# A change to a kernel

A Trainium2 kernel in raw Bass. Each change is traced through the code before it is run; then its result is given, and at the end why.

## The inputs

From the reference program:

~~~python
kernel_name = 'mk_rec_standalone_d1_rec_r8_ae1014'
_drawn_inputs = setup_inputs
def setup_inputs(seed: int=0):
    np.random.seed(seed)
    _w = jnp.asarray
    def _rec_inputs():
        import jax
        import jax.numpy as jnp
        _rk = jax.random.key(seed)
        r_x0 = -0.000520686 + 1.00062 * jax.random.normal(jax.random.fold_in(_rk, 1), (2048, 32, 32), jnp.float32)
        return r_x0
    r_x0 = _rec_inputs()
    def _L0_rec_setup():
        import jax, jax.numpy as jnp
        import numpy as np
        B, M, D = (256, 32, 32)
        H1, H2 = (128, 64)
        def _cin_layer(x0, x, kernel):
            m = x0.shape[1]
            h_prev = x.shape[1]
            W = kernel.reshape(m, h_prev, kernel.shape[1])
            return jnp.einsum('bmd,bhd,mho->bod', x0, x, W)
        key = jax.random.key(seed)
        ks = jax.random.split(key, 5)
        x0 = jax.random.normal(ks[0], (B, M, D), dtype=jnp.float32)
        k1 = jax.random.normal(ks[1], (M * M, M), dtype=jnp.float32) * 0.05
        k2 = jax.random.normal(ks[2], (M * M, H1), dtype=jnp.float32) * 0.05
        k3 = jax.random.normal(ks[3], (M * H1, H2), dtype=jnp.float32) * 0.05
        kf = jax.random.normal(ks[4], (M + H1 + H2, 1), dtype=jnp.float32) * 0.05
        return {'x0': x0, 'k1': k1, 'k2': k2, 'k3': k3, 'kf': kf}
    _L0_rec_all = _L0_rec_setup()
    _L0_rec_in = {k: v for k, v in _L0_rec_all.items() if k in ('k1', 'k2', 'k3', 'kf')}
    del _L0_rec_all
    return {'r_x0': r_x0, 'L0_rec_k1': _L0_rec_in['k1'], 'L0_rec_k2': _L0_rec_in['k2'], 'L0_rec_k3': _L0_rec_in['k3'], 'L0_rec_kf': _L0_rec_in['kf']}
def setup_inputs(seed=0):
    import zlib
    import numpy as np
    out = dict(_drawn_inputs(seed))
    spreads = {}
    factors = {}
    for name, (base, spread) in spreads.items():
        noise = np.random.default_rng([zlib.crc32(name.encode()), seed]).standard_normal(out[name].shape)
        drawn = base * np.exp(spread * noise) if base else spread * noise
        out[name] = jnp.asarray(drawn.astype(out[name].dtype))
    for name, factor in factors.items():
        out[name] = (out[name] * factor).astype(out[name].dtype)
    return out
~~~

## The kernel

This version passes the check below. Lines that stand in the diff are not repeated here, as marked.

~~~python
from contextlib import ExitStack
import numpy as np
import concourse.bass as bass
from concourse import mybir
F32 = mybir.dt.float32
BF16 = mybir.dt.bfloat16
ALU = mybir.AluOpType
ACT = mybir.ActivationFunctionType
AX = mybir.AxisListType
B, M, D = 2048, 32, 32
H1, H2 = 128, 64
G = M
Q = 4
P = Q * M
BLOCK = 4096
BLOCKS = B * D // BLOCK
CHUNK = 512
HALF = BLOCK // 2
PAIRS = HALF // CHUNK
PAIR = 2 * CHUNK
QUARTER = BLOCK // Q
BCH = CHUNK // D
PARTS = 3
WRAP = 2 * M
ZERO, A, B_, C = (0, 0), (9, 2), (6, 6), (7, 8)
ROWS = M + A[0] + A[1] * (Q - 1)
UV, UW, VW, WW = range(4)
TILES = 4
FIRST = {UV: (ZERO, A), UW: (ZERO, B_), VW: (A, C), WW: (B_, C)}
SECOND = {UW: (ZERO, C), VW: (A, B_)}
HALFWAY = slice((Q - 1) * M, P)
def index(pair, q, i):
    return tuple((i + first + step * q) % M for first, step in pair)
def rows_of_tables():
    orders = [[index(FIRST[t], q, i) for q in range(Q) for i in range(M)] for t in range(TILES)]
    rows = [[a * M + c for a, c in o] for o in orders] + [[c * M + a for a, c in o] for o in orders]
    return np.array(rows + [[(p % M) * (M + 1) for p in range(P)]])
def selections():
    pick = np.zeros((M, PARTS, Q, M), np.float32)
    fold = np.zeros((Q, M, 2, M), np.float32)
    home, fix = {}, np.zeros((P, 2, 2, P), np.float32)
    for q in range(Q):
        for i in range(M):
            for m in index((B_, C), q, i):
                pick[m, :, q, i] += 1
                fold[q, i, :, m] += 1
            for n, t in enumerate((UV, WW)):
                home[frozenset(index(FIRST[t], q, i))] = (n, q * M + i)
    for source, t in enumerate((UW, VW)):
        for q in range(Q):
            for i in range(M):
                n, row = home[frozenset(index(SECOND[t], q, i))]
                fix[q * M + i, n, source, row] += 1
    return (pick.reshape(PARTS * M, P),
            np.concatenate([fix.reshape(P, 4 * P), fold.reshape(P, 2 * M)], axis=1))
def wait(engine, semaphore, value):
    if not isinstance(value, int) or value > 0:
        engine.wait_ge(semaphore, value)
def cin_kernel(nc, x_blk, k1g, k2t, k3t, kf, pick, fixes, out, t_tab):
    with ExitStack() as ctx:
        def sb(name, shape, dt=F32):
            return ctx.enter_context(nc.sbuf_tensor(name, shape, dt))
        def pb(name, shape):
            return ctx.enter_context(nc.psum_tensor(name, shape, F32))
        def sem(name):
            return ctx.enter_context(nc.semaphore(name))
        r0 = [sb(f"r0_{u}", [P, BLOCK]) for u in range(2)]
        r1 = [sb(f"r1_{u}", [P, BLOCK]) for u in range(2)]
        x4 = [sb(f"x4_{u}", [P, QUARTER]) for u in range(2)]
        split = [sb(f"split_{u}", [P, PARTS, QUARTER], BF16) for u in range(2)]
        xs = [sb(f"xs_{u}", [M * PARTS, BLOCK], BF16) for u in range(2)]
        low = [sb(f"low_{u}", [P, QUARTER]) for u in range(2)]
        feat = [sb(f"feat_{u}", [P, HALF]) for u in range(2)]
# ... lines 74 to 83 stand in the diff
        tl = sb("tl", [P, TILES, G])
        tr = sb("tr", [P, TILES, G])
        td = sb("td", [P, G])
        w = sb("w", [P, TILES, 2 * G])
        wf = sb("wf", [P, 4 * G])
        kf1 = sb("kf1", [P, 1])
        pick32 = sb("pick32", [M * PARTS, P])
        picks = sb("picks", [M * PARTS, P], BF16)
        fixs = sb("fixs", [P, 4 * P + 2 * M])
        ones = sb("ones", [3 * M, 1])
        tree = sb("tree", [3 * M, PAIRS * BCH, D // 2])
        sums = sb("sums", [3 * M, BLOCKS * PAIRS * BCH])
        result = sb("result", [1, BLOCKS, 2, PAIRS * BCH])
        rot = [pb(f"rot_{p}", [P, PAIR]) for p in range(2)]
        acc = [pb(f"acc_{p}", [P, CHUNK]) for p in range(2)]
        logit = [pb(f"logit_{h}", [P, CHUNK]) for h in range(2)]
        fixes_ps = logit
        fold_ps = logit[0][0:2 * M, 2 * G:4 * G]
# ... lines 102 to 115 stand in the diff
            sem(n) for n in ("high_ready", "low_ready", "mid_ready", "split_ready"))
        rot_ready = sem("rot_ready")
        xs_free = sem("xs_free")
        squares_ready = sem("squares_ready")
        products_ready = sem("products_ready")
        feat_ready = sem("feat_ready")
        acc_ready = sem("acc_ready")
        y_ready = sem("y_ready")
        xy_ready = sem("xy_ready")
        level = sem("level")
        sums_ready = sem("sums_ready")
        last_sums, logits_ready, result_ready = sem("last_sums"), sem("logits_ready"), sem("result_ready")
        LEVELS = 4
        block = ctx.enter_context(nc.Block())
        def x_rows(s, offset, pattern):
            return bass.AP(tensor=x_blk.tensor, offset=s * (ROWS * BLOCK) + offset, ap=pattern)
        def table(left, right, quadrants=Q):
            (a, da), (c, dc) = left, right
            return bass.AP(tensor=t_tab.tensor, offset=(a * WRAP + c) * G,
                           ap=[[(da * WRAP + dc) * G, quadrants], [(WRAP + 1) * G, M], [1, G]])
        def part(r, j):
            return r[:].rearrange("q (half j c) -> q half j c", half=2, c=CHUNK)[:, :, j, :]
# ... lines 138 to 157 stand in the diff
            def load_x4(s, u):
                sp.dma_start(x4[u][:], x_rows(s, 0, [[QUARTER, Q], [BLOCK, M], [1, QUARTER]])
                             ).then_inc(x4_in[u], 16)
            def place_parts(u):
# ... lines 162 to 211 stand in the diff
            sp.dma_start(flat_out[:, 0:most], flat[:, 0:most]).then_inc(stored, 16)
            sp.wait_ge(result_ready, 6)
            sp.dma_start(flat_out[:, most:], flat[:, most:]).then_inc(stored, 16)
# ... lines 215 to 226 stand in the diff
                nc.scalar.activation(split[u][:, 1, :], low[u][:], ACT.Copy).then_inc(mid_ready, 1)
            act.wait_ge(x4_in[0], 16)
# ... lines 229 to 236 stand in the diff
            act.wait_ge(ts_ready, 4)
            whole = t_tab.rearrange("p m g -> p (m g)")
# ... lines 239 to 244 stand in the diff
                for half in range(2):
                    y = slice((2 * half + 1) * M, (2 * half + 2) * M)
                    x1 = slice(2 * half * M, (2 * half + 1) * M)
                    nc.scalar.activation(ysh[p][x1, :], acc[p][y, :], ACT.Identity, bias=kf1[y, :]
                                         ).then_inc(y_ready, 1)
            def step(it):
                for u in range(2):
                    k = 2 * it + u
                    for j in range(PAIRS):
                        g = PAIRS * k + j
                        p = j % 2
                        act.wait_ge(rot_ready, g + 1)
                        wait(act, acc_ready, g - 1)
# ... lines 258 to 274 stand in the diff
                            if j == 2:
                                act.wait_ge(low_ready, k + 3)
                                mid(u)
            step(0)
            with act.Fori(1, BLOCKS // 2 - 1) as it:
                step(it)
            step(BLOCKS // 2 - 1)
            for g in range(PAIRS * BLOCKS - 2, PAIRS * BLOCKS):
                shift_y(g, g % 2)
        @block.gpsimd
        def _(pool):
            def split_low(u, n):
                pool.wait_ge(high_ready, n)
                nc.gpsimd.tensor_tensor(low[u][:], x4[u][:], split[u][:, 0, :], ALU.subtract).then_inc(low_ready, 1)
# ... lines 289 to 295 stand in the diff
            pool.dma_start(td[0:2 * M, :], bass.AP(tensor=t_tab.tensor, offset=0, ap=[[0, 2], [(WRAP + 1) * G, M], [1, G]])
                           ).then_inc(td_in, 16)
            pool.dma_start(td[2 * M:, :], bass.AP(tensor=t_tab.tensor, offset=2 * M * WRAP * G,
                                                  ap=[[0, 2], [G, M], [1, G]])).then_inc(td_in, 16)
            split_low(1, 2)
            def sum_over_d(k, u):
                pool.wait_ge(xy_ready, PAIRS * k + PAIRS)
                src = xy[u][:].rearrange("p (b d) -> p b d", d=D)
                width = D // 2
                for n in range(LEVELS):
                    nc.gpsimd.tensor_tensor(tree[:, :, 0:width], src[:, :, 0:width], src[:, :, width:2 * width],
                                            ALU.add).then_inc(level, 1)
                    pool.wait_ge(level, LEVELS * k + n + 1)
                    src, width = tree, width // 2
                nc.gpsimd.tensor_tensor(sums[:, bass.ds(k * (PAIRS * BCH), PAIRS * BCH)], tree[:, :, 0], tree[:, :, 1],
                                        ALU.add).then_inc(sums_ready, 1)
                pool.wait_ge(sums_ready, k + 1)
            def step(it):
                for u in range(2):
                    k = 2 * it + u
                    if not isinstance(k, int) or k + 2 < BLOCKS:
                        split_low(u, k + 3)
                    if not isinstance(k, int) or k >= 1:
                        sum_over_d(k - 1, (u + 1) % 2)
            step(0)
            with pool.Fori(1, BLOCKS // 2 - 1) as it:
                step(it)
# ... lines 323 to 344 stand in the diff
                wait(dve, acc_ready, g - 1)
                nc.vector.tensor_tensor(halves(prod[p][:, UV, :]), part(r0[u], j), part(r1[u], j), ALU.mult
                                        ).then_inc(products_ready, 1)
            def multiply_w(g, j, p, u):
                dve.wait_ge(squares_ready, g + 1)
                nc.vector.tensor_tensor(halves(prod[p][:, UW, :]), halves(rot[p][:]), part(r0[u], j), ALU.mult
                                        ).then_inc(products_ready, 1)
                nc.vector.tensor_tensor(halves(prod[p][:, VW, :]), halves(rot[p][:]), part(r1[u], j), ALU.mult
                                        ).then_inc(products_ready, 1)
            def multiply_xy(g, j, p, u):
                dve.wait_ge(y_ready, 2 * g + 2)
                nc.vector.tensor_tensor(xy[u][:, j * CHUNK:(j + 1) * CHUNK], acc[p][0:3 * M, :], ysh[p][:], ALU.mult
                                        ).then_inc(xy_ready, 1)
            def sum_last(j):
                g = PAIRS * (BLOCKS - 1) + j
                at = g * BCH
                dve.wait_ge(xy_ready, g + 1)
                nc.vector.tensor_reduce(sums[:, at:at + BCH],
                                        xy[1][:, j * CHUNK:(j + 1) * CHUNK].rearrange("p (b d) -> p b d", d=D),
                                        AX.X, ALU.add).then_inc(last_sums, 1)
            def copy_logits(n):
                s0, s1 = LOGIT_PARTS[n]
                row, at = logit_place(s0)
                dve.wait_ge(logits_ready, 2 * n + 2)
                for half in range(2):
                    nc.vector.tensor_copy(
# ... lines 371 to 425 stand in the diff
                            copy_logits(0)
            step(0)
            with dve.Fori(1, BLOCKS // 2 - 1) as it:
                step(it)
            step(BLOCKS // 2 - 1)
            for j in range(PAIRS - 2, PAIRS):
                multiply_xy(PAIRS * (BLOCKS - 1) + j, j, j % 2, (BLOCKS - 1) % 2)
                sum_last(j)
                copy_logits(j - 1)
        @block.tensor
        def _(pe):
            def chunks(j):
                return [slice(half * HALF + j * CHUNK, half * HALF + (j + 1) * CHUNK) for half in range(2)]
            def rotate(g, j, p, u, it):
                if j == 0:
                    pe.wait_ge(xs_in[u], 16 * Q * (it + 1))
                wait(pe, products_ready, 3 * (g - 2) + 3)
                for half, c in enumerate(chunks(j)):
                    mm = nc.tensor.matmul(rot[p][:, half * CHUNK:(half + 1) * CHUNK], picks[:], xs[u][:, c],
                                          start=True, stop=True)
                mm.then_inc(rot_ready, 1)
            def contract(g, k, j, p, u):
                wait(pe, xy_ready, g - 1)
                for t in (UW, VW, UV, WW):
                    if t == WW:
                        pe.wait_ge(squares_ready, g + 1)
                    else:
                        pe.wait_ge(products_ready, 3 * g + t + 1)
                    for half in range(2):
                        mm = nc.tensor.matmul(acc[p][2 * half * M:(2 * half + 2) * M, :], w[:, t, :],
                                              prod[p][:, t, half * CHUNK:(half + 1) * CHUNK],
                                              start=(t == UW), stop=False, skip_group_check=True)
                    if t == UW and j == PAIRS - 2:
                        mm.then_inc(xs_free, 1)
                    if t == VW and isinstance(g, int) and g == 0:
                        pe.wait_ge(fixed, 3)
                        nc.tensor.matmul(fold_ps, fixs[:, 4 * P:], w[:, WW, :], start=True, stop=True
                                         ).then_inc(fold_ready, 1)
                if isinstance(g, int) and g == 0:
                    pe.wait_ge(wf_ready, 6)
                if j == 0:
                    pe.wait_ge(feat_ready, k + 1)
                nc.tensor.matmul(acc[p][:], wf[:], feat[u][:, j * CHUNK:(j + 1) * CHUNK], start=False,
                                 stop=True, skip_group_check=True).then_inc(acc_ready, 1)
            def logits(n):
                s0, s1 = LOGIT_PARTS[n]
                row, at = logit_place(s0)
                for half in range(2):
                    rows = slice(2 * half * M, (2 * half + 1) * M)
# ... lines 475 to 481 stand in the diff
                nc.tensor.matmul(rot[0][0:M + 1, n * CHUNK:(n + 1) * CHUNK], vk[:], k2s[:, n * CHUNK:(n + 1) * CHUNK],
                                 start=True, stop=True).then_inc(t_ready, 1)
            pe.wait_ge(picks_ready, 1)
            pe.wait_ge(ts_ready, 4)
            rotate(0, 0, 0, 0, 0)
            rotate(1, 1, 1, 0, 0)
            pe.wait_ge(w_ready, 4)
            pe.wait_ge(fix_in, 16)
            for n in range(2):
                for source, t in enumerate((UW, VW)):
                    at = (2 * n + source) * P
                    mm = nc.tensor.matmul(fixes_ps[n][:, 0:2 * G], fixs[:, at:at + P], w[:, t, :],
                                          start=(source == 0), stop=(source == 1))
                mm.then_inc(fix_ready, 1)
            def step(it):
                for u in range(2):
                    k = 2 * it + u
                    for j in range(PAIRS):
                        g = PAIRS * k + j
                        nj, nu = (j + 1) % PAIRS, (u + (j + 1) // PAIRS) % 2
                        if not isinstance(g, int) or 0 < g and g + 1 < PAIRS * BLOCKS:
                            rotate(g + 1, nj, nj % 2, nu, it + (u + (j + 1) // PAIRS) // 2)
                        if isinstance(k, int) and k == BLOCKS - 1:
                            if j == 0:
                                pe.wait_ge(sums_ready, BLOCKS // 2)
                                logits(0)
                            if j == PAIRS - 1:
                                pe.wait_ge(sums_ready, BLOCKS - 1)
                                logits(1)
                        contract(g, k, j, j % 2, u)
            step(0)
            with pe.Fori(1, BLOCKS // 2 - 1) as it:
                step(it)
            step(BLOCKS // 2 - 1)
            pe.wait_ge(last_sums, PAIRS)
            logits(2)
def kernel(r_x0, L0_rec_k1, L0_rec_k2, L0_rec_k3, L0_rec_kf):
    import concourse.bacc as bacc
    from concourse.bass_utils import run_bass_kernel_spmd
    x = np.asarray(r_x0).transpose(1, 0, 2).reshape(M, BLOCKS, BLOCK).transpose(1, 0, 2)
    pick, fixes = selections()
    arrays = {
# ... lines 524 to 530 stand in the diff
    }
    nc = bacc.Bacc("TRN2", target_bir_lowering=False, num_devices=1)
    ins = [nc.dram_tensor(n, a.shape, mybir.dt.from_np(a.dtype), kind="ExternalInput").ap()
           for n, a in arrays.items()]
    out = nc.dram_tensor("logit", (B, 1), F32, kind="ExternalOutput").ap()
    t_tab = nc.dram_tensor("t_tab", (WRAP + 1, WRAP, G), F32, kind="Internal").ap()
    cin_kernel(nc, *ins, out, t_tab)
    return run_bass_kernel_spmd(nc, [arrays], core_ids=[0]).results[0]["logit"]
~~~

## The check

Each version is built for the chip and then run in the instruction-level simulator with its race detector on. The run must end, and the outputs must be finite and agree with the reference within bounds. A version can fail by a data race, a semaphore race, a deadlock, NaN or inf, wrong values, a read of memory that it has not written, or a refusal by the build. The simulator fills memory that was never written with NaN and refuses most reads of bytes that still belong to an earlier tile. The race detector takes semaphore waits and drains, with what follows from them, as order. Queue order serves between TensorE's matmuls and transposes, except in the row-tile case below; on another engine it does not order a compute instruction's write after an earlier compute instruction's read, whatever the distance. It also counts as data races, when nothing orders them, two engines on one PSUM bank and 32-partition quadrant, reads included; two matmuls from different row tiles of one tiling mode into one bank and quadrant; and two Pool instructions in which different Q7 cores both read or both write the same 16 partitions, the cores being counted from each operand's start partition. A wait on an engine's compute instruction covers its earlier compute instructions. Most reads of SBUF or PSUM bytes last written under another tensor's name are refused, padding included.

## Change 1, to the kernel above

~~~diff
--- before.py
+++ after.py
@@ -74,10 +74,9 @@
         xy = [sb(f"xy_{u}", [3 * M, PAIRS * CHUNK]) for u in range(2)]
         prod = [sb(f"prod_{p}", [P, TILES, PAIR]) for p in range(2)]
         ysh = [sb(f"ysh_{p}", [3 * M, CHUNK]) for p in range(2)]
-        k3s = r0[1][:, 0:M * H2].rearrange("h (m o) -> h m o", o=H2)
-        k3kf = r1[1][:, 0:M * H2].rearrange("h (m o) -> h m o", o=H2)
-        k2s = r1[1][:, M * H2:M * H2 + M * G]
-        kf3b = sb("kf3b", [H1, H2])
+        k3s = r0[1][:, 0:M // 2 * H1].rearrange("p (m h) -> p m h", h=H1)
+        k2s = r1[1][:, 0:M * G]
+        kf3 = sb("kf3", [2 * H2, 2])
         vk = sb("vk", [H1, M + 1])
         ts = sb("ts", [M + 1, 2, M * G])
         k1s = sb("k1s", [P, 2 * TILES + 1, G])
@@ -102,14 +101,16 @@
         kf3_in, k2_in, kf2_in, kf1_in = (sem(n) for n in ("kf3_in", "k2_in", "kf2_in", "kf1_in"))
         k3_in = [sem(f"k3_in{half}") for half in range(2)]
         pick_in, fix_in, k1_in = sem("pick_in"), sem("fix_in"), sem("k1_in")
-        first_in = [sem(f"first_in{j}") for j in range(PAIRS)]
-        t_out, t_in, t_last_in, td_in = (sem(n) for n in ("t_out", "t_in", "t_last_in", "td_in"))
+        pair_in = [sem(f"pair_in{j}") for j in range(PAIRS)]
+        t_out, t_first_in, t_in, t_last_in, td_in = (
+            sem(n) for n in ("t_out", "t_first_in", "t_in", "t_last_in", "td_in"))
         r_in = [sem(f"r_in{u}") for u in range(2)]
         x4_in = [sem(f"x4_in{u}") for u in range(2)]
         xs_in = [sem(f"xs_in{u}") for u in range(2)]
         feat_in = [sem(f"feat_in{u}") for u in range(2)]
         stored = sem("stored")
-        cleared, picks_ready, k3kf_ready, v_ready = sem("cleared"), sem("picks_ready"), sem("k3kf_ready"), sem("v_ready")
+        cleared, kf3_cleared, picks_ready = sem("cleared"), sem("kf3_cleared"), sem("picks_ready")
+        v_summed, v_ready = sem("v_summed"), sem("v_ready")
         t_ready, ts_ready, w_ready, fix_ready, fixed, fold_ready, wf_ready = (
             sem(n) for n in ("t_ready", "ts_ready", "w_ready", "fix_ready", "fixed", "fold_ready", "wf_ready"))
         high_ready, low_ready, mid_ready, split_ready = (
@@ -138,20 +139,18 @@
         LOGIT_PARTS = [(0, BLOCKS // 2), (BLOCKS // 2, BLOCKS - 1), (BLOCKS - 1, BLOCKS)]
         def logit_place(s):
             return M * (s // (BLOCKS // 2)), s % (BLOCKS // 2) * PAIRS * BCH
-        T_READS = 16 * (2 * TILES - 2)
-        POOL_T_READS = 16 * 2
-        V_HALVES = [slice(0, M // 2), slice(M // 2, M)]
+        K3_HALVES = [slice(0, M // 4), slice(M // 4, M // 2)]
         @block.sync
         def _(sp):
             def load_r(s, u):
                 sp.dma_start(r0[u][:], x_rows(s, 0, [[0, Q], [BLOCK, M], [1, BLOCK]])).then_inc(r_in[u], 16)
                 sp.dma_start(r1[u][:], x_rows(s, A[0] * BLOCK, [[A[1] * BLOCK, Q], [BLOCK, M], [1, BLOCK]])
                              ).then_inc(r_in[u], 16)
-            def load_first(j):
+            def load_pair(s, u, j):
                 for r, (first, step) in ((r0, ZERO), (r1, A)):
-                    sp.dma_start(part(r[0], j),
-                                 x_rows(0, first * BLOCK + j * CHUNK,
-                                        [[step * BLOCK, Q], [BLOCK, M], [HALF, 2], [1, CHUNK]])).then_inc(first_in[j], 16)
+                    sp.dma_start(part(r[u], j),
+                                 x_rows(s, first * BLOCK + j * CHUNK,
+                                        [[step * BLOCK, Q], [BLOCK, M], [HALF, 2], [1, CHUNK]])).then_inc(pair_in[j], 16)
             def load_feat(s, u):
                 sp.dma_start(feat[u][2 * M:, :], x_rows(s, 0, [[HALF, 2], [BLOCK, M], [1, HALF]])
                              ).then_inc(feat_in[u], 16)
@@ -162,50 +161,62 @@
                 for c in range(Q):
                     sp.dma_start(xs[u][:, c * QUARTER:(c + 1) * QUARTER], split[u][c * M:(c + 1) * M, :, :]
                                  ).then_inc(xs_in[u], 16)
-            sp.dma_start(kf3b[:], bass.AP(tensor=kf.tensor, offset=M + H1, ap=[[0, H1], [1, H2]])).then_inc(kf3_in, 16)
             for half in range(2):
-                sp.dma_start(k3s[:, V_HALVES[half], :], k3t[:, V_HALVES[half], :]).then_inc(k3_in[half], 16)
+                sp.dma_start(k3s[:, K3_HALVES[half], :], k3t[:, K3_HALVES[half], :]).then_inc(k3_in[half], 16)
+            sp.dma_start(k2s, k2t).then_inc(k2_in, 16)
             load_x4(0, 0)
-            sp.dma_start(k2s, k2t).then_inc(k2_in, 16)
-            load_x4(1, 1)
-            load_first(0)
-            load_first(1)
+            sp.dma_start(pick32[:], pick).then_inc(pick_in, 16)
+            load_pair(0, 0, 0)
+            sp.dma_start(k1s[:], k1g).then_inc(k1_in, 16)
+            sp.dma_start(fixs[:], fixes).then_inc(fix_in, 16)
+            load_pair(0, 0, 1)
             sp.wait_ge(split_ready, 1)
             sp.wait_ge(xs_free, 1)
             place_parts(0)
+            sp.wait_ge(t_out, 32)
+            for t in (UW, VW):
+                left, right = FIRST[t]
+                sp.dma_start(tl[:, t, :], table(left, right)).then_inc(t_first_in, 16)
+                sp.dma_start(tr[:, t, :], table(right, left)).then_inc(t_first_in, 16)
+            for t in (UV, WW):
+                sp.dma_start(tl[:, t, :], table(*FIRST[t])).then_inc(t_in, 16)
+            for half in range(2):
+                sp.dma_start(kf1[(2 * half + 1) * M:(2 * half + 2) * M, :], kf[0:M, :]).then_inc(kf1_in, 16)
             load_feat(0, 0)
-            sp.wait_ge(t_out, 32)
-            for t in (UW, VW, UV, WW):
-                left, right = FIRST[t]
-                sp.dma_start(tl[:, t, :], table(left, right)).then_inc(t_in, 16)
-                if t in (UW, VW):
-                    sp.dma_start(tr[:, t, :], table(right, left)).then_inc(t_in, 16)
+            load_x4(1, 1)
+            load_pair(0, 0, 2)
+            load_pair(0, 0, 3)
+            sp.wait_ge(t_ready, 2)
+            load_pair(1, 1, 0)
             load_x4(2, 0)
-            load_first(2)
-            load_first(3)
-            def step(it, blocks=BLOCKS):
+            load_pair(1, 1, 1)
+            sp.wait_ge(split_ready, 2)
+            sp.wait_ge(xs_free, 2)
+            place_parts(1)
+            load_feat(1, 1)
+            load_pair(1, 1, 2)
+            load_x4(3, 1)
+            load_pair(1, 1, 3)
+            def following(k, u):
+                inner = not isinstance(k, int)
+                nxt = (u + 1) % 2
+                if inner or k + 1 < BLOCKS:
+                    sp.wait_ge(split_ready, k + 2)
+                    sp.wait_ge(xs_free, k + 2)
+                    place_parts(nxt)
+                if inner or k + 3 < BLOCKS:
+                    load_x4(k + 3, nxt)
+                if inner or k + 1 < BLOCKS:
+                    sp.wait_ge(products_ready, 3 * PAIRS * k)
+                    load_r(k + 1, nxt)
+                    sp.wait_ge(acc_ready, PAIRS * k)
+                    load_feat(k + 1, nxt)
+            following(1, 1)
+            with sp.Fori(1, BLOCKS // 2 - 2) as it:
                 for u in range(2):
-                    k = 2 * it + u
-                    nxt = (u + 1) % 2
-                    inner = not isinstance(k, int)
-                    if inner or k + 1 < blocks:
-                        sp.wait_ge(split_ready, k + 2)
-                        sp.wait_ge(xs_free, k + 2)
-                        place_parts(nxt)
-                    if inner or k + 3 < blocks:
-                        load_x4(k + 3, nxt)
-                    if inner or k + 1 < blocks:
-                        if not inner and k == 0:
-                            sp.wait_ge(t_ready, 2)
-                        wait(sp, products_ready, 3 * PAIRS * k)
-                        load_r(k + 1, nxt)
-                        wait(sp, acc_ready, PAIRS * k)
-                        load_feat(k + 1, nxt)
-            step(0)
-            with sp.Fori(1, BLOCKS // 2 - 2) as it:
-                step(it)
-            step(BLOCKS // 2 - 2)
-            step(BLOCKS // 2 - 1)
+                    following(2 * it + u, u)
+            for k in range(BLOCKS - 4, BLOCKS):
+                following(k, k % 2)
             flat_out, flat = out.rearrange("b one -> one b"), result[:].rearrange("one s h n -> one (s h n)")
             most = (BLOCKS - 1) * 2 * PAIRS * BCH
             sp.wait_ge(result_ready, 4)
@@ -215,12 +226,10 @@
             sp.wait_ge(stored, 32)
         @block.scalar
         def _(act):
+            act.wait_ge(kf3_cleared, 1)
+            for half in range(2):
+                act.dma_start(kf3[half * H2:(half + 1) * H2, half:half + 1], kf[M + H1:, :]).then_inc(kf3_in, 16)
             act.dma_start(vk[:, M:M + 1], kf[M:M + H1, :]).then_inc(kf2_in, 16)
-            act.dma_start(pick32[:], pick).then_inc(pick_in, 16)
-            act.dma_start(fixs[:], fixes).then_inc(fix_in, 16)
-            act.dma_start(k1s[:], k1g).then_inc(k1_in, 16)
-            for half in range(2):
-                act.dma_start(kf1[(2 * half + 1) * M:(2 * half + 2) * M, :], kf[0:M, :]).then_inc(kf1_in, 16)
             def high(u):
                 nc.scalar.activation(split[u][:, 0, :], x4[u][:], ACT.Copy).then_inc(high_ready, 1)
             def mid(u):
@@ -229,8 +238,6 @@
             high(0)
             act.wait_ge(low_ready, 1)
             mid(0)
-            act.wait_ge(x4_in[1], 16)
-            high(1)
             act.wait_ge(t_ready, 2)
             for copy in range(2):
                 nc.scalar.copy(ts[:, copy, CHUNK:], rot[0][0:M + 1, CHUNK:]).then_inc(ts_ready, 1)
@@ -239,6 +246,9 @@
             both = ts[:].rearrange("p copy n -> p (copy n)")
             act.dma_start(whole[0:M, :], both[0:M, :]).then_inc(t_out, 16)
             act.dma_start(whole[M:2 * M + 1, :], both).then_inc(t_out, 16)
+            def square_x(it, u):
+                act.wait_ge(feat_in[u], 16 * it + 16)
+                nc.scalar.activation(feat[u][0:2 * M, :], feat[u][2 * M:, :], ACT.Square).then_inc(feat_ready, 1)
             def shift_y(g, p):
                 act.wait_ge(acc_ready, g + 1)
                 wait(act, xy_ready, g - 1)
@@ -258,17 +268,26 @@
                         nc.scalar.activation(prod[p][:, WW, :], rot[p][:], ACT.Square).then_inc(squares_ready, 1)
                         if not isinstance(g, int) or g >= 2:
                             shift_y(g - 2, p)
-                        early = isinstance(k, int) and k == 0
-                        if early and j == 1:
-                            act.wait_ge(low_ready, 2)
-                            mid(1)
-                            act.wait_ge(kf1_in, 32)
-                        if j == (1 if early else 0):
-                            act.wait_ge(feat_in[u], 16 * it + 16)
-                            nc.scalar.activation(feat[u][0:2 * M, :], feat[u][2 * M:, :], ACT.Square
-                                                 ).then_inc(feat_ready, 1)
+                        if isinstance(k, int) and k == 0:
+                            if j == 1:
+                                act.wait_ge(x4_in[1], 16)
+                                high(1)
+                                square_x(it, u)
+                                act.wait_ge(low_ready, 2)
+                                mid(1)
+                                act.wait_ge(kf1_in, 32)
+                            if j == 3:
+                                act.wait_ge(x4_in[0], 32)
+                                act.wait_ge(xs_in[0], 16 * Q)
+                                high(0)
+                            continue
+                        if j == 0:
+                            square_x(it, u)
+                        if isinstance(k, int) and k == 1 and j == 0:
+                            act.wait_ge(low_ready, 3)
+                            mid(0)
                         if not isinstance(k, int) or k + 2 < BLOCKS:
-                            if j == (1 if early else 0):
+                            if j == 0:
                                 act.wait_ge(x4_in[u], 16 * it + 32)
                                 act.wait_ge(xs_in[u], 16 * Q * (it + 1))
                                 high(u)
@@ -289,7 +308,6 @@
                 pool.wait_ge(mid_ready, n)
                 nc.gpsimd.tensor_tensor(split[u][:, 2, :], low[u][:], split[u][:, 1, :], ALU.subtract
                                         ).then_inc(split_ready, 1)
-            split_low(0, 1)
             pool.wait_ge(t_out, 32)
             for t in (UV, WW):
                 pool.dma_start(tr[:, t, :], table(*FIRST[t][::-1])).then_inc(t_last_in, 16)
@@ -323,22 +341,23 @@
             step(BLOCKS // 2 - 1)
         @block.vector
         def _(dve):
+            nc.vector.memset(kf3[:], 0.0).then_inc(kf3_cleared, 1)
             nc.vector.memset(wf[:], 0.0).then_inc(cleared, 1)
             nc.vector.memset(ones[:], 1.0).then_inc(xs_free, 2)
             for p in range(2):
                 nc.vector.memset(ysh[p][M:2 * M, :], 0.0).then_inc(cleared, 1)
-            dve.wait_ge(kf3_in, 16)
-            for half, ms in enumerate(V_HALVES):
-                dve.wait_ge(k3_in[half], 16)
-                nc.vector.tensor_tensor(k3kf[:, ms, :], k3s[:, ms, :], kf3b[:].rearrange("h (one o) -> h one o", one=1)
-                                        .to_broadcast([H1, M // 2, H2]), ALU.mult).then_inc(k3kf_ready, 1)
-                dve.wait_ge(k3kf_ready, half + 1)
-                nc.vector.tensor_reduce(vk[:, ms], k3kf[:, ms, :], AX.X, ALU.add).then_inc(v_ready, 1)
-            dve.wait_ge(pick_in, 16)
-            nc.vector.tensor_copy(picks[:], pick32[:]).then_inc(picks_ready, 1)
+            dve.wait_ge(v_summed, 1)
+            nc.vector.tensor_copy(vk[:, 0:M].rearrange("h (half m) -> h m half", half=2),
+                                  acc[0][:, 0:M].rearrange("h (m half) -> h m half", half=2)).then_inc(v_ready, 1)
+            dve.wait_ge(high_ready, 1)
+            nc.vector.tensor_tensor(low[0][:], x4[0][:], split[0][:, 0, :], ALU.subtract).then_inc(low_ready, 1)
             dve.wait_ge(t_ready, 1)
             for copy in range(2):
                 nc.vector.tensor_copy(ts[:, copy, 0:CHUNK], rot[0][0:M + 1, 0:CHUNK]).then_inc(ts_ready, 1)
+            dve.wait_ge(mid_ready, 1)
+            nc.vector.tensor_tensor(split[0][:, 2, :], low[0][:], split[0][:, 1, :], ALU.subtract).then_inc(split_ready, 1)
+            dve.wait_ge(pick_in, 16)
+            nc.vector.tensor_copy(picks[:], pick32[:]).then_inc(picks_ready, 1)
             def halves(a):
                 return a.rearrange("q (half c) -> q half c", half=2)
             def multiply_uv(g, j, p, u):
@@ -371,55 +390,62 @@
                         result[:, s0:s1, half, :],
                         logit[half][row:row + 1, at:at + (s1 - s0) * PAIRS * BCH].rearrange(
                             "one (s n) -> one s n", n=PAIRS * BCH)).then_inc(result_ready, 1)
-            def weights():
-                dve.wait_ge(k1_in, 16)
-                nc.vector.tensor_tensor(w[:, :, 0:G], k1s[:, 0:TILES, :], k1s[:, TILES:2 * TILES, :], ALU.add
-                                        ).then_inc(w_ready, 1)
-                dve.wait_ge(t_in, T_READS)
-                dve.wait_ge(t_last_in, POOL_T_READS)
-                nc.vector.tensor_tensor(w[:, :, G:], tl[:], tr[:], ALU.add).then_inc(w_ready, 1)
-                dve.wait_ge(w_ready, 2)
-                nc.vector.tensor_copy(w[HALFWAY, VW, 0:G], k1s[HALFWAY, VW, :]).then_inc(w_ready, 1)
-                nc.vector.tensor_copy(w[HALFWAY, VW, G:], tl[HALFWAY, VW, :]).then_inc(w_ready, 1)
-                for n, t in enumerate((UV, WW)):
-                    dve.wait_ge(fix_ready, n + 1)
-                    nc.vector.tensor_tensor(w[:, t, :], w[:, t, :], fixes_ps[n][:, 0:2 * G], ALU.subtract
-                                            ).then_inc(fixed, 1)
-                dve.wait_ge(fixed, 2)
-                nc.vector.tensor_scalar(w[:, WW, :], w[:, WW, :], 0.5, None, ALU.mult).then_inc(fixed, 1)
-                dve.wait_ge(cleared, 1)
-                dve.wait_ge(td_in, 32)
-                for half in range(2):
-                    rows = slice((2 + half) * M, (3 + half) * M)
-                    nc.vector.tensor_copy(wf[rows, (2 * half + 1) * G:(2 * half + 2) * G], td[rows, :]
-                                          ).then_inc(wf_ready, 1)
-                dve.wait_ge(fold_ready, 1)
-                for half in range(2):
-                    rows = slice(half * M, (half + 1) * M)
-                    for n, given in enumerate((k1s[rows, 2 * TILES, :], td[rows, :])):
-                        nc.vector.tensor_tensor(wf[rows, (2 * half + n) * G:(2 * half + n + 1) * G], given,
-                                                fold_ps[rows, n * G:(n + 1) * G], ALU.subtract).then_inc(wf_ready, 1)
+            dve.wait_ge(pair_in[0], 32)
+            multiply_uv(0, 0, 0, 0)
+            dve.wait_ge(k1_in, 16)
+            nc.vector.tensor_tensor(w[:, :, 0:G], k1s[:, 0:TILES, :], k1s[:, TILES:2 * TILES, :], ALU.add
+                                    ).then_inc(w_ready, 1)
+            dve.wait_ge(w_ready, 1)
+            nc.vector.tensor_copy(w[HALFWAY, VW, 0:G], k1s[HALFWAY, VW, :]).then_inc(w_ready, 1)
+            dve.wait_ge(pair_in[1], 32)
+            multiply_uv(1, 1, 1, 0)
+            dve.wait_ge(t_first_in, 16 * 4)
+            nc.vector.tensor_tensor(w[:, UW:VW + 1, G:], tl[:, UW:VW + 1, :], tr[:, UW:VW + 1, :], ALU.add
+                                    ).then_inc(w_ready, 1)
+            dve.wait_ge(w_ready, 3)
+            nc.vector.tensor_copy(w[HALFWAY, VW, G:], tl[HALFWAY, VW, :]).then_inc(w_ready, 1)
+            multiply_w(0, 0, 0, 0)
+            dve.wait_ge(t_in, 16 * 2)
+            dve.wait_ge(t_last_in, 16 * 2)
+            for n, t in enumerate((UV, WW)):
+                nc.vector.tensor_tensor(w[:, t, G:], tl[:, t, :], tr[:, t, :], ALU.add).then_inc(w_ready, 1)
+            for n, t in enumerate((UV, WW)):
+                dve.wait_ge(w_ready, 5 + n)
+                dve.wait_ge(fix_ready, n + 1)
+                nc.vector.tensor_tensor(w[:, t, :], w[:, t, :], fixes_ps[n][:, 0:2 * G], ALU.subtract
+                                        ).then_inc(fixed, 1)
+            dve.wait_ge(fixed, 2)
+            nc.vector.tensor_scalar(w[:, WW, :], w[:, WW, :], 0.5, None, ALU.mult).then_inc(fixed, 1)
+            dve.wait_ge(cleared, 1)
+            dve.wait_ge(td_in, 32)
+            for half in range(2):
+                rows = slice((2 + half) * M, (3 + half) * M)
+                nc.vector.tensor_copy(wf[rows, (2 * half + 1) * G:(2 * half + 2) * G], td[rows, :]
+                                      ).then_inc(wf_ready, 1)
+            multiply_w(1, 1, 1, 0)
+            dve.wait_ge(fold_ready, 1)
+            for half in range(2):
+                rows = slice(half * M, (half + 1) * M)
+                for n, given in enumerate((k1s[rows, 2 * TILES, :], td[rows, :])):
+                    nc.vector.tensor_tensor(wf[rows, (2 * half + n) * G:(2 * half + n + 1) * G], given,
+                                            fold_ps[rows, n * G:(n + 1) * G], ALU.subtract).then_inc(wf_ready, 1)
             def step(it):
                 for u in range(2):
                     k = 2 * it + u
                     for j in range(PAIRS):
                         g = PAIRS * k + j
                         p = j % 2
-                        if not isinstance(g, int) or g != 1:
-                            if isinstance(k, int) and k == 0:
-                                dve.wait_ge(first_in[j], 32)
-                            elif j == 0:
-                                dve.wait_ge(r_in[u], 32 * it + 32 * u)
-                            multiply_uv(g, j, p, u)
+                        if isinstance(g, int) and g < 2:
+                            continue
+                        if isinstance(k, int) and k < 2:
+                            dve.wait_ge(pair_in[j], 32 * (k + 1))
+                        elif j == 0:
+                            dve.wait_ge(r_in[u], 32 * it)
+                        multiply_uv(g, j, p, u)
                         multiply_w(g, j, p, u)
-                        if isinstance(g, int) and g == 0:
-                            dve.wait_ge(first_in[1], 32)
-                            multiply_uv(1, 1, 1, 0)
-                            weights()
-                        if not isinstance(g, int) or g >= 2:
-                            if j == 2:
-                                wait(dve, sums_ready, k - 1)
-                            multiply_xy(g - 2, (j - 2) % PAIRS, p, u if j >= 2 else (u + 1) % 2)
+                        if j == 2:
+                            wait(dve, sums_ready, k - 1)
+                        multiply_xy(g - 2, (j - 2) % PAIRS, p, u if j >= 2 else (u + 1) % 2)
                         if isinstance(k, int) and k == BLOCKS - 1 and j >= 2:
                             sum_last(j - 2)
                         if isinstance(k, int) and k == BLOCKS - 1 and j == 2:
@@ -475,7 +501,13 @@
                     nc.tensor.matmul(logit[half][row:row + 1, at:at + (s1 - s0) * PAIRS * BCH], ones[rows, :],
                                      sums[rows, s0 * PAIRS * BCH:s1 * PAIRS * BCH], start=True, stop=True
                                      ).then_inc(logits_ready, 1)
-            pe.wait_ge(v_ready, 2)
+            pe.wait_ge(kf3_in, 32)
+            for half, ms in enumerate(K3_HALVES):
+                pe.wait_ge(k3_in[half], 16)
+                for m in range(ms.start, ms.stop):
+                    mm = nc.tensor.matmul(acc[0][:, 2 * m:2 * m + 2], k3s[:, m, :], kf3[:], start=True, stop=True)
+            mm.then_inc(v_summed, 1)
+            pe.wait_ge(v_ready, 1)
             pe.wait_ge(kf2_in, 16)
             pe.wait_ge(k2_in, 16)
             for n in range(2):
@@ -524,7 +556,8 @@
         "x_blk": np.ascontiguousarray(np.concatenate([x, x[:, :ROWS - M]], axis=1)),
         "k1g": np.ascontiguousarray(np.asarray(L0_rec_k1)[rows_of_tables()].transpose(1, 0, 2)),
         "k2t": np.ascontiguousarray(np.asarray(L0_rec_k2).T),
-        "k3t": np.ascontiguousarray(np.asarray(L0_rec_k3).reshape(M, H1, H2).transpose(1, 0, 2)),
+        "k3t": np.ascontiguousarray(np.asarray(L0_rec_k3).reshape(2, M // 2, H1, H2).transpose(0, 3, 1, 2)
+                                    ).reshape(2 * H2, M // 2, H1),
         "kf": np.ascontiguousarray(L0_rec_kf),
         "pick": pick,
         "fixes": fixes,
~~~

### Trace

1. The diff, in order.
 - Views: `k3s` moves to r0[1] columns 0:2048, `k2s` to r1[1] columns 0:1024; `kf3` [128,2] replaces `kf3b`.
 - Semaphores: `pair_in[j]` replaces `first_in[j]`; `t_first_in`, `kf3_cleared` and `v_summed` are new.
 - sync: startup loads reordered; `load_pair` serves blocks 0 and 1; the loop becomes `following`.
 - scalar: kf3 loads; `high(1)`, `mid(1)`, `high(0)` and `mid(0)` move; `square_x` is split out.
 - gpsimd: `split_low(0, 1)` goes; vector takes that work on low[0], split[0].
 - vector: kf3 memset, vk copied from acc[0], `weights()` inlined among products of g=0 and g=1.
 - tensor: 16 small matmuls into acc[0]; host `k3t` has a new layout.

2. Does the new v come out right? `k3t` row half*64+o, column m, h holds k3[half*16+m, h, o]. kf3 has kf in column `half` of rows 64*half to 64*half+63, zeros elsewhere. Matmul m gives acc[0] column 2m+half = v[h, half*16+m], and the copy puts it in vk column half*16+m. For m=0: columns 0 and 1 go to vk 0 and 16; for m=15: columns 30 and 31 go to vk 15 and 31. The values agree. Each matmul has `start=True` on its own two columns, so clearing written-bits loses no data.

3. Who writes kf3 first? The vector memset raises `kf3_cleared`; scalar waits 1 before both DMAs; PE waits `kf3_in` 32. PE waits `k3_in[half]` 16 for each k3 half. vector waits `v_summed` 1 before reading acc[0], and PE waits `v_ready` 1 before touching it again. PSUM reads by vector with fp32 output are legal. This closes.

4. Can `load_pair(1, 1, 0)` overwrite k3s or k2s early? It sits behind `sp.wait_ge(t_ready, 2)`, raised by the second k2 matmul; that covers the earlier PE matmuls reading k3s. Closed by that wait.

5. The split chain. `high_ready`: high(0)=1, high(1)=2 at k=0 j=1, high(0)=3 at j=3. `low_ready`: vector 1, pool `split_low(1, 2)` 2, `split_low(0, 3)` 3; mid(0) at k=1 waits 3. `split_ready`: vector 1, pool 2, 3. x4[0] is reloaded after `split_ready` 1 and `t_out` 32, which follow both readers. split[0] is rewritten only after `xs_in[0]` 64. Counts agree.

6. `w_ready` now: 1 for the low G columns, 2 the HALFWAY copy, 3 the UW/VW high columns, 4 their HALFWAY copy, 5 and 6 for UV and WW. PE's `pe.wait_ge(w_ready, 4)` precedes the fix matmuls, which read only w[:, UW] and w[:, VW]; complete at 4. The `fixed` subtractions wait 5 and 6. This is consistent.

7. Do the `products_ready` numbers still name the right products? Formerly vector ran uv(0)=1, w(0)=2,3, uv(1)=4, w(1)=5,6, matching PE's `3 * g + t + 1` for what each wait needs. The new order is:
 - `multiply_uv(0, 0, 0, 0)` gives 1.
 - `multiply_uv(1, 1, 1, 0)` gives 2.
 - `multiply_w(0, 0, 0, 0)` gives UW=3, VW=4.
 - `multiply_w(1, 1, 1, 0)` gives 5, 6.
 `contract` is unchanged. At g=0, t=UW=1 it waits `products_ready` 2, which uv(1) meets. The wait does not cover UW(0), whose increment is the third. Then t=VW waits 3, which UW(0) meets, while VW(0) is the fourth.

8. Does another PE wait cover UW(0)? Before `contract(0, ...)` PE waits `w_ready` 4 and `fix_in` 16. The fourth `w_ready` increment is the HALFWAY high copy, issued on vector just before `multiply_w(0, ...)`. At g=0 `wait(pe, xy_ready, g - 1)` emits nothing, no rotate is issued (`0 < g`), and `wf_ready` comes only at the end. `squares_ready` and `fixed` waits come after the UW matmuls. So PE reads prod[0][:, UW, :] from SBUF with nothing ordering it after the vector write. VW is the same: its `fixed` 3 wait stands after the VW matmuls.
 The timing is close too: after `w_ready` 4 PE has four 64-column matmuls, while vector has two 1024-element products with a PSUM operand.

9. The same shift at g=1: `rotate(2, ...)` waits `3 * (2 - 2) + 3` = 3, met by UW(0), and overwrites rot[0] while VW(0), the fourth, may still read it. But PE reaches it only after contract(0), which waits `fixed` 3 behind multiply_w(0) on vector; that one is covered. contract(1) waits 5 for UW and 6 for VW; counts 5 and 6 are exactly UW(1) and VW(1). UV(1) waits 4, covered. From g=2 on, uv=7, w=8,9 is the old numbering: a middle trip k=10, g=40 gives 121, 122, 123, and the last, g=63, gives 190, 191, 192. Only g=0 is broken.

10. `pair_in[0]`: block 0 raises it by 32, block 1 by another 32. Before issuing block 1's pair sync waits only `split_ready` 1, `xs_free` 1, `t_out` 32 and `t_ready` 2. vector's `dve.wait_ge(pair_in[0], 32)` comes after all its increments feeding those. So block 1's increments are not ordered after that wait, and on the DMA side two loads can share the semaphore in flight. The Trainium skill's DMA page warns that a shared count can then be filled by the later DMA. A semaphore race is therefore possible too. Its increments come behind four first-table reads, two more tables, kf1, feat, x4 and two block-0 pairs on the queue, so contract(0)'s read is likely reached earlier.

11. Weighing. Forecast: the race detector is expected to find PE's read of prod[0][:, UW, :] in contract(0) unordered with vector's write, a fault of every schedule. The same access could surface as a read of unwritten SBUF if PE gets there first, and the `pair_in` sharing as a semaphore race; both rank behind it.

Verdict before the run: it fails with a data race (chance of passing: 3 in 100).

### Result

The version failed with a data race.

~~~text
RaceCondition: Single-core race (core 0)
READ(prod_0) without proper synchronization with prior op WRITE(prod_0) which is DVE instruction #18, but this READ is only synchronized with DVE instructions through #17.
Prior Instruction I-662 : DVE TensorTensor wait:S[squares_ready]>=1 out=[dt.float32@prod_0_set+1024:[[4096, 128], [1, 1024]]] in=[dt.float32@rot_0_set:[[1024, 128], [1, 1024]], dt.float32@r0_0_set:[[4096, 128], [2048, 2], [1, 512]]] op=AluOpType.mult  update:S[products_ready]++1
Current Instruction I-992 :  PE Matmult wait:S[products_ready]>=2 out=[dt.float32@acc_0_set:[[512, 64], [1, 512]]] in=[dt.float32@prod_0_set+1024:[[4096, 128], [1, 512]], dt.float32@w_set+64:[[256, 128], [1, 64]]] start_tensor_calc=True stop_tensor_calc=False tile_size=(128, 64) tile_position=(0, 0) 
~~~

## Trying a fix

Steps 7 and 8 found it: I-992 waits `products_ready` 2, met by DVE instruction #17, while #18 (I-662) writes UW(0) as count 3. VW(0) is equally short by one. Step 10's shared `pair_in` is mended too.

~~~diff
--- before.py
+++ after.py
@@ -102,5 +102,5 @@
         k3_in = [sem(f"k3_in{half}") for half in range(2)]
         pick_in, fix_in, k1_in = sem("pick_in"), sem("fix_in"), sem("k1_in")
-        pair_in = [sem(f"pair_in{j}") for j in range(PAIRS)]
+        pair_in = [[sem(f"pair_in{u}_{j}") for j in range(PAIRS)] for u in range(2)]
         t_out, t_first_in, t_in, t_last_in, td_in = (
             sem(n) for n in ("t_out", "t_first_in", "t_in", "t_last_in", "td_in"))
@@ -151,5 +151,5 @@
                     sp.dma_start(part(r[u], j),
                                  x_rows(s, first * BLOCK + j * CHUNK,
-                                        [[step * BLOCK, Q], [BLOCK, M], [HALF, 2], [1, CHUNK]])).then_inc(pair_in[j], 16)
+                                        [[step * BLOCK, Q], [BLOCK, M], [HALF, 2], [1, CHUNK]])).then_inc(pair_in[u][j], 16)
             def load_feat(s, u):
                 sp.dma_start(feat[u][2 * M:, :], x_rows(s, 0, [[HALF, 2], [BLOCK, M], [1, HALF]])
@@ -391,5 +391,5 @@
                         logit[half][row:row + 1, at:at + (s1 - s0) * PAIRS * BCH].rearrange(
                             "one (s n) -> one s n", n=PAIRS * BCH)).then_inc(result_ready, 1)
-            dve.wait_ge(pair_in[0], 32)
+            dve.wait_ge(pair_in[0][0], 32)
             multiply_uv(0, 0, 0, 0)
             dve.wait_ge(k1_in, 16)
@@ -398,5 +398,5 @@
             dve.wait_ge(w_ready, 1)
             nc.vector.tensor_copy(w[HALFWAY, VW, 0:G], k1s[HALFWAY, VW, :]).then_inc(w_ready, 1)
-            dve.wait_ge(pair_in[1], 32)
+            dve.wait_ge(pair_in[0][1], 32)
             multiply_uv(1, 1, 1, 0)
             dve.wait_ge(t_first_in, 16 * 4)
@@ -439,5 +439,5 @@
                             continue
                         if isinstance(k, int) and k < 2:
-                            dve.wait_ge(pair_in[j], 32 * (k + 1))
+                            dve.wait_ge(pair_in[u][j], 32)
                         elif j == 0:
                             dve.wait_ge(r_in[u], 32 * it)
@@ -477,5 +477,5 @@
                         pe.wait_ge(squares_ready, g + 1)
                     else:
-                        pe.wait_ge(products_ready, 3 * g + t + 1)
+                        pe.wait_ge(products_ready, 3 * g + t + (2 if isinstance(g, int) and g == 0 else 1))
                     for half in range(2):
                         mm = nc.tensor.matmul(acc[p][2 * half * M:(2 * half + 2) * M, :], w[:, t, :],
~~~

At g=0 the waits become 3 for UW, 4 for VW and 2 for UV; vector reaches all of them without needing contract(0). The VW wait also covers rotate(2). Each block's pair loads now own a semaphore that reaches exactly 32, so no uncounted increment can arrive. Four more semaphores stay within the 256 on the core, of which some are reserved, unless left-out code uses many more. The remaining risk is a fault in the startup order that the first race hid. Chance of passing: 84 in 100.

The patched version passed the check.

The pass confirms the raised waits for UW(0) and VW(0); the patched version was not run on a chip. It cures the fault and keeps the hoisted products. The split `pair_in` was not tested alone. In the cause, "met by DVE instruction #17" is false: count 2 is met by uv(1), #15, while #17 is the HALFWAY copy behind `w_ready` 4. `rotate(2, ...)` still waits 3, and relies on contract(0) for VW(0).

## Why change 1 failed

A threshold names a product only while the increments keep the order that its formula assumes. That rule rests on the code's counts and on the Trainium skill's overview, which says that engines run in parallel and are ordered only through semaphores. In the passing kernel vector ran uv(0), UW(0), VW(0), uv(1), so 2 and 3 named UW(0) and VW(0). A chip could read the slice before or during its write; this was not run.

The trace in hindsight. Steps 7 and 8 decided it, and both hold: one shows the count taken by uv(1), the other that `w_ready` 4 ends just before `multiply_w(0, 0, 0, 0)`. Recounted: 16 blocks of 4 pairs give g=63 last, with 190, 191, 192, so the formula needs its correction at g=0 alone. Step 1 is false in one point that does not bear on the verdict: `k3s` does not move. It lay in r0[1] columns 0:2048 before the change too, since `M * H2` and `M // 2 * H1` are both 2048; only its layout changes. `k2s` does move.

The result settles step 11's doubt over which fault is met first. The shared `pair_in` of step 10 was not reported. By the code, block 1's increments are ordered neither after vector's wait for 32 nor after block 0's increments, which is the condition for a semaphore race. The patched version gives each block its own semaphores, so its pass does not show whether the checker would have flagged the sharing.

To carry over. When a change hoists one instruction past others that increment the same counting semaphore, number the increments again in the new issue order and compare each waiter's threshold with the producer it is meant to name, the first trips above all. Other waits already passed can still leave the needed write just outside their cover.
